# A change to a kernel

A Trainium2 kernel in raw Bass. Each change is traced through the code before it is run; then its result is given, and at the end why.

## The inputs

From the reference program:

~~~python
kernel_name = 'mk_xattn_seq_d2_seqx_r8_1e7703'
~~~

The reference program's inputs, by name, type and shape:

~~~text
x: float32 [32, 64, 256]
ctx_2048: float32 [32, 64, 256]
mask_Bx1xSxS2_ff0: float32 [32, 1, 64, 64]
L0_xattn_ln1_w: float32 [256]
L0_xattn_ln1_b: float32 [256]
L0_xattn_ln2_w: float32 [256]
L0_xattn_ln2_b: float32 [256]
L0_xattn_maa_x: float32 [256]
L0_xattn_maa_w1: float32 [256, 160]
L0_xattn_maa_w2: float32 [5, 32, 256]
L0_xattn_maa_stack: float32 [1, 5, 256]
L0_xattn_time_decay: float32 [256]
L0_xattn_td_w1: float32 [256, 64]
L0_xattn_td_w2: float32 [64, 256]
L0_xattn_u: float32 [32, 8, 1]
L0_xattn_Wr: float32 [256, 256]
L0_xattn_Wk: float32 [256, 256]
L0_xattn_Wv: float32 [256, 256]
L0_xattn_Wg: float32 [256, 256]
L0_xattn_Wo: float32 [256, 256]
L0_xattn_gn_w: float32 [256]
L0_xattn_gn_b: float32 [256]
L0_xattn_ffn_maa_k: float32 [256]
L0_xattn_ffn_maa_r: float32 [256]
L0_xattn_Wfk: float32 [256, 256]
L0_xattn_Wfr: float32 [256, 256]
L0_xattn_Wfv: float32 [256, 256]
L1_xattn_Wq: float32 [256, 256]
L1_xattn_bq: float32 [256]
L1_xattn_Wk: float32 [256, 64]
L1_xattn_bk: float32 [64]
L1_xattn_Wv: float32 [256, 64]
L1_xattn_bv: float32 [64]
L1_xattn_Wo: float32 [256, 256]
L1_xattn_bo: float32 [256]
L1_xattn_gamma: float32 [256]
L1_xattn_beta: float32 [256]
~~~

## The kernel

This version passes the check below. Parts that the changes do not touch are left out, as marked.

~~~python
import concourse.bass as bass
from concourse import mybir
from contextlib import ExitStack
B, L, E, H, S = 32, 64, 256, 32, 8
P = 128
GB = 8
G = B // GB
T = GB * L
NT = T // P
DM, DD = 32, 64
KVH, GR = 8, 4
NST = 16
WEIGHTS = [("w1", 5 * DM), ("td1", DD), ("Wv", E), ("Wk", E), ("Wr", E), ("Wg", E), ("Wo", E), ("Wfk", E),
           ("Wfr", E), ("Wfv", E), ("Q", E), ("K", E), ("V", KVH * S), ("O", E)]
W_AT, W_ALL = {}, 0
for _n, _w in WEIGHTS:
    W_AT[_n] = (W_ALL, _w)
    W_ALL += _w
W_MIX = W_AT["Wv"][0]
W_FIRST = W_AT["Wo"][0]
VECS = ["ln1_w", "ln1_b", "ln2_w", "ln2_b", "maa_x", "st0", "st1", "st2", "st3", "st4", "decay", "u",
        "gn_w", "gn_b", "fk", "fr", "bq", "bk"]
VI = {n: i for i, n in enumerate(VECS)}
C_ID, C_S, C_SUM, C_CEN, NCONST = 0, 1, 9, 10, 11
C_AVG = NCONST * P
C_SPR = C_AVG + H // 2
C_ALL = C_SPR + 2 * P
NPART, PQ = 3, 32
M_G, M_K, NMASK = 0, 4, 8
NSET = 7
NROW = 3 * E + KVH * S
def xattn_kernel(nc, x, ctxT, srows, s0_in, mask, wpack, w2a, w2b, td2, vecs, consts, ones, masks, rows, out):
    f32 = mybir.dt.float32
    bf16 = mybir.dt.bfloat16
    ALU = mybir.AluOpType
    ACT = mybir.ActivationFunctionType
    AX = mybir.AxisListType
    MUL, ADD, SUB, MAX = ALU.mult, ALU.add, ALU.subtract, ALU.max
    es = ExitStack()
    with es:
        def sb(name, shape):
            return es.enter_context(nc.sbuf_tensor(name, shape, f32))
# ... lines 43 to 47 left out
        Ct = sb("Ct", [P, C_ALL])
        mk = sb("mk", [P, NMASK])
        rowt = sb("rowt", [P, NROW])
        qsc = sb("qsc", [P, GR])
        qbi = sb("qbi", [P, 2, GR])
        kbi = sb("kbi", [P, 2, 4])
        onef = sb("onef", [NPART * PQ, 2, P])
        one = es.enter_context(nc.sbuf_tensor("one", [NPART * PQ, 2, P], bf16))
# ... lines 56 to 69 left out
        xs = sb("xs", [P, 2, GB, L + 1])
        sx = sb("sx", [P, 2, GB, L])
        xmx = sb("xmx", [P, 2, GB, L])
        h1a = sb("h1a", [P, T])
        h1b = sb("h1b", [DM, T])
# ... lines 75 to 88 left out
        sq = sb("sq", [P, 2, T])
# ... lines 90 to 93 left out
        cb = sb("cb", [P, 2, GB, L])
        xc = sb("xc", [P, 2, GB, L + 1])
        qd = sb("qd", [P, 2, GB, GR, L])
# ... lines 97 to 101 left out
        x3 = sb("x3", [P, NT, E])
# ... lines 103 to 105 left out
        bank = [es.enter_context(nc.psum_tensor(f"bank{i}", [P, 512], f32)) for i in range(8)]
        def b(i, kind=None):
            if kind == "time":
                return bank[i][:, :].rearrange("p (b l) -> p b l", l=L)
            if kind == "token":
                return bank[i][:, :].rearrange("p (t e) -> p t e", e=E)
            return bank[i][:, :]
        def W(n, kh, a=0, w=None):
            at, width = W_AT[n]
            return Wt[:, kh, at + a:at + a + (width if w is None else w)]
        def vec(n, h):
            return vt[:, h, VI[n]:VI[n] + 1]
        def C(i):
            return Ct[:, i * P:(i + 1) * P]
# ... lines 120 to 122 left out
        vst = [xn[:, :, :].rearrange("p t e -> p (t e)").bitcast(bf16).rearrange("p (q n) -> p q n", n=T),
               xs[:, :, :, :].rearrange("p h b l -> p (h b l)")[:, 0:2 * T].bitcast(bf16).rearrange("p (q n) -> p q n", n=T)]
        def as_time(t):
            return t.rearrange("p (b l) -> p b l", l=L)
        def as_tokens(t):
            return t[:, :, :, :].rearrange("p h b l -> p (h b l)").rearrange("p (t e) -> p t e", e=E)
        def as_tok2(t):
            return t[:, :, :].rearrange("p h n -> p (h n)").rearrange("p (t e) -> p t e", e=E)
        KEY, XA, H1, TD1, TD2, VB, KB, RB, GTB, UB = (
            (2, 3), (0, 1), (0, 1), 2, (3, 0), (1, 2), (3, 0), (1, 2), (3, 0), (1, 2))
        VAL, OTB, VAR, W1B, RGB, SPR, WOB, XB, FKB, FRB, FVB, HTB, QB = (
            6, (4, 5), 7, (4, 5), 7, (6, 7), (4, 5), (6, 7), (4, 5), (6, 7), (4, 5), (6, 7), (4, 5))
        VR, SCB, PTB, OB, RO = (0, 1), (2, 3), (4, 5), 6, 7
        XXX = [(j, h) for h in range(2) for j in (1, 2, 0, 3)] + [(4, 0), (4, 1)]
        BY_DVE = (1, 2)
        def added(n, mine):
            return sum((j in BY_DVE) == mine for j, _ in XXX[:n])
        def sem(n):
            return es.enter_context(nc.semaphore(n))
        ld_x, ld_c, ld_s, ld_m, ld_w, ld_w2, ld_wm, ld_cn, ld_id, ld_one, ld_v, st_out = map(
# ... lines 143 to 152 left out
        a_xs = [sem(f"a_xs{k}") for k in range(2)]
        d_row = [sem(f"d_row{k}") for k in range(2)]
        d_sx = [sem(f"d_sx{k}") for k in range(2)]
        (d_xm0, p_h1, a_h1, p_xx, d_tj, q_xm, p_td1, a_hw, p_td2, a_ew, a_w, p_v, a_v, p_k, a_k, p_r, a_r,
         p_g, a_th, a_hi, d_lo, a_mid, q_lo, ld_vst, d_xm, d_g2, d_z, p_us, d_uv) = map(sem, (
             "d_xm0 p_h1 a_h1 p_xx d_tj q_xm p_td1 a_hw p_td2 a_ew a_w p_v a_v p_k a_k p_r a_r "
             "p_g a_th a_hi d_lo a_mid q_lo ld_vst d_xm d_g2 d_z p_us d_uv").split())
        (p_vr, d_s0, d_a, d_sc, q_pr, p_rd, p_o, a_oc, a_sq) = map(sem, "p_vr d_s0 d_a d_sc q_pr p_rd p_o a_oc a_sq".split())
        (p_var, d_vs, d_vi, a_sd, p_rg, a_rg, p_sp, d_t1, d_t2, d_og, p_wo, d_x1, d_mixc, p_fk, a_rk, a_kk, p_fr, a_tr, p_fv, d_y1,
         d_hid, q_hb, p_hT, a_hT, ld_h, p_q, a_qd, p_K, d_kd, a_kd, p_V, d_V) = map(sem, (
             "p_var d_vs d_vi a_sd p_rg a_rg p_sp d_t1 d_t2 d_og p_wo d_x1 d_mixc p_fk a_rk a_kk p_fr a_tr p_fv d_y1 "
             "d_hid q_hb p_hT a_hT ld_h p_q a_qd p_K d_kd a_kd p_V d_V").split())
        (p_s, d_ms, d_mx, q_dx, a_ex, p_pt, a_pt, p_av, d_ri2, d_on, p_ot, a_ot, p_w1, d_x3, q_fg, q_fb) = map(sem, (
            "p_s d_ms d_mx q_dx a_ex p_pt a_pt p_av d_ri2 d_on p_ot a_ot p_w1 d_x3 q_fg q_fb").split())
        block = es.enter_context(nc.Block())
        @block.sync
        def _(sp):
            def load_x(g):
                sp.dma_start(xt[:, :, :], x[bass.ds(g, 1), :, :, :].rearrange("a p t e -> (a p) t e")).then_inc(ld_x, 16)
            def load_c(g):
                sp.dma_start(ct[:, :, :, :], ctxT[bass.ds(g, 1), :, :, :, :].rearrange("a p h b l -> (a p) h b l")).then_inc(ld_c, 16)
            def load_s(g):
                sp.dma_start(s0t[:, :, :, :], s0_in[bass.ds(g, 1), :, :, :, :].rearrange("a p h b j -> (a p) h b j")).then_inc(ld_s, 16)
            def load_m(g):
                for h in range(2):
                    sp.dma_start(mt[h * L:(h + 1) * L, :, :],
                                 mask[bass.ds(g, 1), :, :, :].rearrange("a l b s -> (a l) b s")).then_inc(ld_m, 16)
            def store(g):
                sp.wait_ge(q_fb, g * NT + NT)
                sp.dma_start(out[bass.ds(g, 1), :, :, :].rearrange("a p t e -> (a p) t e"), x3[:, :, :]).then_inc(st_out, 16)
            def load_h(g):
                sp.dma_start(hid[:, :, :], x[bass.ds(g, 1), :, :, :].rearrange("a p t e -> (a p) t e")).then_inc(ld_h, 16)
            def gather_parts(g):
                sp.wait_ge(d_xm, g * 4 + 4)
                sp.wait_ge(q_xm, g * 6 + 6)
                for i, ready in enumerate((a_hi, a_mid, q_lo)):
                    sp.wait_ge(ready, g * 2 + 2)
                    if i == 0:
                        sp.wait_ge(p_xT[0], g * 2 + 2)
                    for h in range(2):
                        for e in range(2):
                            at = PQ * i + 16 * e
                            sp.dma_start(vst[h][at:at + 16, :, :], part[i][e::2, h * T:(h + 1) * T]).then_inc(ld_vst, 16)
# ... lines 196 to 259 left out
            def add_mixes(g, first, end):
                for n in range(first, end):
                    j, h = XXX[n]
                    if j in BY_DVE:
                        continue
                    pool.wait_ge(d_tj, g * 10 + n + 1)
                    pool.wait_ge(p_g, g * 2)
                    eng.tensor_tensor(xm[j][:, h, :, :], tj[:, n % 2, :, :], xs[:, h, :, 1:L + 1], ADD).then_inc(q_xm, 1)
            def last_part(g):
                pool.wait_ge(q_xm, g * 6 + 6)
                pool.wait_ge(d_xm, g * 4 + 4)
                for h in range(2):
                    pool.wait_ge(a_mid, g * 2 + h + 1)
                    cut = slice(h * T, (h + 1) * T)
                    eng.tensor_tensor(part[2][:, cut], rest[:, h, :], part[1][:, cut], SUB).then_inc(q_lo, 1)
            def read_state(g, t):
                pool.wait_ge(d_sc, g * NST + t + 1)
                if t == 0:
                    pool.wait_ge(a_r, g * 2 + 2)
                    pool.wait_ge(p_rd, g * NST)
                if t >= 2:
                    pool.wait_ge(p_rd, g * NST + t - 1)
                eng.tensor_tensor(pr[:, t % 2, :, :], Sr[:, t % 3, :, :], rT[:, t // 8, :, :], MUL).then_inc(q_pr, 1)
            def less_max(g, t):
                pool.wait_ge(d_mx, g * NST + t + 1)
                if t >= 2:
                    pool.wait_ge(a_ex, g * NST + t - 1)
                eng.tensor_tensor(dx[:, t % 2, :, :], sc[:, t % 2, :, :],
                                  nmx[:, t % 3, :].unsqueeze(2).to_broadcast([P, 8, L]), ADD).then_inc(q_dx, 1)
            def residual(g):
                pool.wait_ge(d_hid, g * 2 + 2)
                pool.wait_ge(p_hT, g * 2 + 2)
                eng.tensor_tensor(hid[:, :, :], hid[:, :, :], rowt[:, 0:E].unsqueeze(1).to_broadcast([P, NT, E]), ADD).then_inc(q_hb, 1)
            def finish(g, tiles=range(NT)):
                for t in tiles:
                    pool.wait_ge(a_xn[2], g * NT + t + 1)
                    eng.tensor_tensor(x3[:, t, :], x3[:, t, :], rowt[:, E:2 * E], MUL).then_inc(q_fg, 1)
                    pool.wait_ge(q_fg, g * NT + t + 1)
                    eng.tensor_tensor(x3[:, t, :], x3[:, t, :], rowt[:, 2 * E:3 * E], ADD).then_inc(q_fb, 1)
            def part_one(a, c, f):
                if a is not None:
                    add_mixes(a, 0, 6)
                if c is not None:
                    rstd(1, c)
                if a is not None:
                    add_mixes(a, 6, 10)
                if f is not None:
                    rstd(2, f)
                if a is not None:
                    last_part(a)
                    rstd(0, a + 1)
                if f is not None:
                    finish(f)
                if c is not None:
                    residual(c)
            def part_two(r, a):
                for t in range(NST):
                    if r is not None:
                        read_state(r, t)
                    if a is not None:
                        less_max(a, t)
# ... lines 321 to 337 left out
        def _(act):
# ... lines 339 to 345 left out
            def norm(k, g, dst, src, tiles=range(NT), ready=None):
                act.wait_ge(q_nm[k], g + 1 if ready is None else ready)
                for t in tiles:
                    eng.activation(dst[:, t, :], src[:, t, :], ACT.Identity, bias=rs[k][:, 3, t:t + 1],
                                   scale=rs[k][:, 1, t:t + 1]).then_inc(a_xn[k], 1)
            def affine(k, g, dst, banks):
                for h in range(2):
                    act.wait_ge(p_xT[k], g * 2 + h + 1)
                    eng.activation(dst[:, h, :, 1:L + 1], b(banks[h], "time"), ACT.Identity, bias=vec(f"ln{k + 1}_b", h),
                                   scale=vec(f"ln{k + 1}_w", h)).then_inc(a_xs[k], 1)
            def copies(g, made, sig, banks, dst):
                for h in range(2):
                    act.wait_ge(made, g * 2 + h + 1)
                    eng.activation(dst[:, h, :, :], b(banks[h], "time"), ACT.Copy).then_inc(sig, 1)
            def half_out(g, h):
                act.wait_ge(p_o, g * 2 + h + 1)
                if h == 0:
                    act.wait_ge(p_fv, g * 2)
                eng.activation(oc[:, h, :], b(RO), ACT.Copy).then_inc(a_oc, 1)
                eng.activation(sq[:, h, :], b(RO), ACT.Square).then_inc(a_sq, 1)
            def exps(g, t):
                act.wait_ge(q_dx, g * NST + t + 1)
                if t >= 2:
                    act.wait_ge(p_pt, g * NST + t - 1)
                eng.activation(ex[:, t % 2, :, :], dx[:, t % 2, :, :], ACT.Exp).then_inc(a_ex, 1)
            def probs(g, t):
                act.wait_ge(p_pt, g * NST + t + 1)
                if t >= 2:
                    act.wait_ge(p_av, g * NST + t - 1)
                eng.activation(PTs[:, t % 2, :, :], b(PTB[t % 2], "time"), ACT.Copy).then_inc(a_pt, 1)
            def turned_half(f, c, o):
                act.wait_ge(p_ot, f * 2 + c + 1)
                eng.activation(cb[:, :, 4 * c:4 * c + 4, :],
                               bank[o][:, :].rearrange("p (b g l) -> p g b l", b=4, g=2), ACT.Copy).then_inc(a_ot, 1)
            def value_parts(a):
                act.wait_ge(p_vr, a * NST)
                act.wait_ge(d_uv, a * 2)
                for h in range(2):
                    act.wait_ge(p_v, a * 2 + h + 1)
                    if h == 0:
                        act.wait_ge(d_tj, a * 10 + 10)
                    cut = slice(h * T, (h + 1) * T)
                    eng.activation(part[0][:, cut], b(VB[h]), ACT.Copy).then_inc(a_hi, 1)
                    eng.activation(vT[:, h, :, :], b(VB[h], "time"), ACT.Copy).then_inc(a_v, 1)
            def decays(a):
                act.wait_ge(d_sc, a * NST)
                for h in range(2):
                    act.wait_ge(p_td2, a * 2 + h + 1)
                    eng.activation(ew[:, h, :, :], b(TD2[h], "time"), ACT.Exp, bias=vec("decay", h)).then_inc(a_ew, 1)
                    act.wait_ge(a_ew, a * 2 + h + 1)
                    eng.activation(wS[:, h, :, 1:L], ew[:, h, :, 0:L - 1], ACT.Exp, scale=-1.0).then_inc(a_w, 1)
            def part_one(a, c, f):
                if c is not None:
                    half_out(c, 1)
                if a is not None:
                    act.wait_ge(d_xm0, a * 2)
                    act.wait_ge(q_xm, a * 6)
                    act.wait_ge(d_xm, a * 4)
                    act.wait_ge(p_vr, a * NST)
                    affine(0, a, xs, XA)
                if f is not None:
                    act.wait_ge(p_q, (f + 1) * 2)
                    for h in range(2):
                        turned_half(f, h, OTB[h])
                if c is not None:
                    act.wait_ge(d_vi, c + 1)
                    act.wait_ge(p_rg, c)
                    eng.activation(rg[:, :, :], vi[:, :, :], ACT.Sqrt).then_inc(a_sd, 1)
                if c is not None:
                    act.wait_ge(p_s, c * NST)
                    act.wait_ge(p_K, c * 2 + 2)
                    for i in range(4):
                        eng.activation(kd[:, 1, :, i, :], b(KEY[1], "time"), ACT.Identity, bias=kbi[:, 1, i:i + 1],
                                       scale=mk[:, M_K + i:M_K + i + 1]).then_inc(a_kd, 1)
                if a is not None:
                    act.wait_ge(p_h1, a * 2 + 1)
                    act.wait_ge(p_td2, a * 2)
                    eng.activation(h1a[:, :], b(H1[0]), ACT.Tanh).then_inc(a_h1, 1)
                    act.wait_ge(p_h1, a * 2 + 2)
                    eng.activation(h1b[:, :], bank[H1[1]][0:DM, :], ACT.Tanh).then_inc(a_h1, 1)
                if c is not None:
                    act.wait_ge(p_rg, c + 1)
                    if f is not None:
                        act.wait_ge(p_w1, f * 2 + 2)
                    eng.activation(cb[0:H, 0, :, :], bank[RGB][0:H, :].rearrange("p (b l) -> p b l", l=L), ACT.Copy).then_inc(a_rg, 1)
                if c is not None:
                    act.wait_ge(d_og, c * 2 + 2)
                    norm(1, c, as_tok2(oc), hid)
                if a is not None:
                    act.wait_ge(p_td1, a + 1)
                    act.wait_ge(p_xx, a * 10 + 8)
                    eng.activation(hw, bank[TD1][0:DD, :], ACT.Tanh).then_inc(a_hw, 1)
                if c is not None:
                    affine(1, c, xc, XB)
# ... lines 440 to 469 left out
                if c is not None:
                    act.wait_ge(p_fv, c * 2 + 2)
                    for h in range(2):
                        act.wait_ge(p_hT, c * 2 + h + 1)
                        eng.activation(cb[:, h, :, :], b(HTB[h], "time"), ACT.Copy).then_inc(a_hT, 1)
                if a is not None:
                    act.wait_ge(d_g2, a * 2)
                    for h in range(2):
                        act.wait_ge(p_g, a * 2 + h + 1)
                        eng.activation(thg[:, h, :], b(GTB[h]), ACT.Tanh, scale=0.5).then_inc(a_th, 1)
                if c is not None:
                    act.wait_ge(p_s, c * NST)
                    for h in range(2):
                        act.wait_ge(p_q, c * 2 + h + 1)
                        for i in range(GR):
                            eng.activation(qd[:, h, :, i, :], b(QB[h], "time"), ACT.Identity, bias=qbi[:, h, i:i + 1],
                                           scale=qsc[:, i:i + 1]).then_inc(a_qd, 1)
            def part_two(r, a):
                for t in range(NST):
                    if a is not None:
                        if t >= 2:
                            probs(a, t - 2)
                    if r is not None and t == 9:
                        half_out(r, 0)
                    if a is not None:
                        exps(a, t)
                    if r is None and t == NST - 3:
                        act.wait_ge(p_q, G * 2)
                        turned_half(a, 0, 0)
                    if r is not None and 10 <= t < 10 + NT:
                        if t == 10:
                            act.wait_ge(p_vr, r * NST + 8)
                        norm(0, r + 1, xn, xt, [t - 10])
                if a is not None:
                    for t in range(NST - 2, NST):
                        probs(a, t)
# ... lines 506 to 521 left out
        def _(dve):
            eng = nc.vector
            def statistics(k, g, src, tiles=range(NT), ready=None):
                for t in tiles:
                    if ready is not None and t % 2 == 0:
                        dve.wait_ge(ready, g * 2 + t // 2 + 1)
                    eng.bn_stats(stats[k][:, t, :], src[:, t, :]).then_inc(d_bn[k], 1)
            def moments(k, g, tiles=range(NT)):
                dve.wait_ge(d_bn[k], g * NT + tiles[-1] + 1)
                if k < 2:
                    dve.wait_ge(q_nm[k], g)
                eng.tensor_copy(marks[:, k:k + 1], stats[k][:, tiles[-1], 0:1])
                for t in tiles:
                    eng.bn_aggr(mv[k][:, t, :], stats[k][:, t, :]).then_inc(d_mv[k], 1)
            def next_moments(g):
                dve.wait_ge(ld_x, g * 16 + 16)
                statistics(0, g, xt)
                moments(0, g)
            def shifts(k, g, dst, src, row):
                eng.tensor_copy(src[:, :, :, 0], srow[:, row, bass.ds(g, 1), :, :].rearrange("p a h b -> p (a h) b")).then_inc(d_row[k], 1)
                for h in range(2):
                    dve.wait_ge(a_xs[k], g * 2 + h + 1)
                    dve.wait_ge(d_row[k], g + 1)
                    eng.tensor_tensor(dst[:, h, :, :], src[:, h, :, 0:L], src[:, h, :, 1:L + 1], SUB).then_inc(d_sx[k], 1)
            def mix(k, g, h, dst, shifted, src, name, sig):
                dve.wait_ge(d_sx[k], g * 2 + h + 1)
                eng.scalar_tensor_tensor(dst, shifted[:, h, :, :], vec(name, h), src[:, h, :, 1:L + 1], MUL, ADD).then_inc(sig, 1)
            def scaled_shifts(g, first, end):
                for n in range(first, end):
                    j, h = XXX[n]
                    dve.wait_ge(p_xx, g * 10 + n + 1)
                    if n >= 2:
                        mine = XXX[n - 2][0] in BY_DVE
                        dve.wait_ge(d_xm if mine else q_xm, g * (4 if mine else 6) + added(n - 1, mine))
                    eng.scalar_tensor_tensor(tj[:, n % 2, :, :], b(n % 4, "time"), vec(f"st{j}", h), sx[:, h, :, :],
                                             ADD, MUL).then_inc(d_tj, 1)
                    if j in BY_DVE:
                        dve.wait_ge(d_tj, g * 10 + n + 1)
                        dve.wait_ge(p_g, g * 2)
                        eng.tensor_tensor(xm[j][:, h, :, :], tj[:, n % 2, :, :], xs[:, h, :, 1:L + 1], ADD).then_inc(d_xm, 1)
            def recur(g, t):
                h, j = divmod(t, 8)
                n = g * NST + t
                eng.tensor_copy(aS[:, t % 2, :, 0], s0t[:, h, :, j]).then_inc(d_s0, 1)
                dve.wait_ge(p_vr, n + 1)
                eng.tensor_tensor(aS[:, t % 2, :, 1:L], b(t % 2, "time")[:, :, 0:L - 1], kT[:, h, :, 0:L - 1], MUL).then_inc(d_a, 1)
                if t == 0:
                    dve.wait_ge(a_w, g * 2 + 2)
                    dve.wait_ge(q_pr, g * NST)
                if t >= 3:
                    dve.wait_ge(q_pr, n - 2)
                dve.wait_ge(d_a, n + 1)
                dve.wait_ge(d_s0, n + 1)
                fl = "p b l -> p (b l)"
                eng.tensor_tensor_scan(Sr[:, t % 3, :, :].rearrange(fl), wS[:, h, :, :].rearrange(fl),
                                       aS[:, t % 2, :, :].rearrange(fl), 0.0, MUL, ADD).then_inc(d_sc, 1)
            def maxima(g, t):
                n = g * NST + t
                dve.wait_ge(p_s, n + 1)
                if t == 0:
                    dve.wait_ge(ld_m, g * 32 + 32)
                if t >= 2:
                    dve.wait_ge(q_dx, n - 1)
                eng.tensor_tensor(sc[:, t % 2, :, :], b(SCB[t % 2], "time"),
                                  mt[:, t // 2, :].unsqueeze(1).to_broadcast([P, 8, L]), ADD).then_inc(d_ms, 1)
                dve.wait_ge(d_ms, n + 1)
                if t >= 3:
                    dve.wait_ge(q_dx, n - 2)
                eng.tensor_reduce(nmx[:, t % 3, :], sc[:, t % 2, :, :], AX.X, MAX, negate=True).then_inc(d_mx, 1)
            def averages(g, t):
                n = g * NST + t
                dve.wait_ge(p_av, n + 1)
                o = bank[OB][:, 0:8 * (S + 1)].rearrange("p (k d) -> p k d", d=S + 1)
                eng.reciprocal(ri2[:, t % 2, :], o[:, :, S]).then_inc(d_ri2, 1)
                dve.wait_ge(d_ri2, n + 1)
                eng.tensor_tensor(On[:, t // 2, t % 2, :, :], o[:, :, 0:S],
                                  ri2[:, t % 2, :].unsqueeze(2).to_broadcast([P, 8, S]), MUL).then_inc(d_on, 1)
            def residual(g, c, o):
                dve.wait_ge(p_w1, g * 2 + c + 1)
                dve.wait_ge(q_hb, g + 1)
                eng.tensor_tensor(x3[:, 2 * c:2 * c + 2, :], b(o, "token"), hid[:, 2 * c:2 * c + 2, :], ADD).then_inc(d_x3, 1)
            def finish(g):
                dve.wait_ge(ld_c, min_c(g))
                for c in range(2):
                    residual(g, c, W1B[c])
            def min_c(g):
                return G * 16 if isinstance(g, int) else (g + 2) * 16
            def part_one(a, c, f):
                if a is not None:
                    dve.wait_ge(p_vr, a * NST)
                    shifts(0, a, sx, xs, 1)
                    dve.wait_ge(p_us, a * 2)
                    dve.wait_ge(a_w, a * 2)
                    for h in range(2):
                        mix(0, a, h, xmx[:, h, :, :], sx, xs, "maa_x", d_xm0)
                if c is not None:
                    dve.wait_ge(p_var, c + 1)
                    eng.tensor_scalar(vs[:, :, :], bank[VAR][:, 0:NT * H].rearrange("p (t k) -> p t k", k=H), 1e-5, None, ADD).then_inc(d_vs, 1)
                    dve.wait_ge(d_vs, c + 1)
                    dve.wait_ge(a_sd, c)
                    eng.reciprocal(vi[:, :, :], vs[:, :, :]).then_inc(d_vi, 1)
                    dve.wait_ge(p_s, c * NST)
                    dve.wait_ge(p_K, c * 2 + 1)
                    for i in range(4):
                        eng.tensor_scalar(kd[:, 0, :, i, :], b(KEY[0], "time"), mk[:, M_K + i:M_K + i + 1], kbi[:, 0, i:i + 1],
                                          MUL, ADD).then_inc(d_kd, 1)
                if c is not None:
                    dve.wait_ge(p_V, c + 1)
                    for i in range(2):
                        for k in range(2):
# ... lines 632 to 639 left out
                if c is not None:
# ... lines 641 to 644 left out
                    for h in range(2):
                        dve.wait_ge(d_t1, c * 2 + h + 1)
                        eng.tensor_scalar(oc[:, h, :], oc[:, h, :], gnh[:, h, 0:1], gnh[:, h, 1:2], MUL, ADD).then_inc(d_t2, 1)
                    for h in range(2):
                        dve.wait_ge(d_t2, c * 2 + h + 1)
                        eng.tensor_tensor(sq[:, h, :], g2[:, h, :], oc[:, h, :], MUL).then_inc(d_og, 1)
                if a is not None:
                    scaled_shifts(a, 2, 6)
                if c is not None:
                    dve.wait_ge(ld_h, c * 16 + 16)
                    for i in range(2):
                        dve.wait_ge(p_wo, c * 2 + i + 1)
                        eng.tensor_tensor(hid[:, 2 * i:2 * i + 2, :], b(WOB[i], "token"), hid[:, 2 * i:2 * i + 2, :], ADD).then_inc(d_x1, 1)
                        statistics(1, c, hid, (2 * i, 2 * i + 1), d_x1)
                    moments(1, c)
                if a is not None:
                    scaled_shifts(a, 6, 10)
                if c is not None:
                    shifts(1, c, cb, xc, 0)
                    for h in range(2):
                        mix(1, c, h, oc[:, h, :].rearrange("p (b l) -> p b l", l=L), cb, xc, "fk", d_mixc)
                    for h in range(2):
                        mix(1, c, h, sq[:, h, :].rearrange("p (b l) -> p b l", l=L), cb, xc, "fr", d_mixc)
                if f is not None:
                    statistics(2, f, x3, ready=d_x3)
                    moments(2, f)
                if a is not None:
                    for h in range(2):
# ... lines 673 to 675 left out
                        eng.tensor_tensor(rest[:, h, :], vT[:, h, :, :].rearrange("p b l -> p (b l)"),
                                          part[0][:, h * T:(h + 1) * T], SUB).then_inc(d_lo, 1)
                    next_moments(a + 1)
                if c is not None:
                    for i in range(2):
                        dve.wait_ge(a_tr, c * 2 + i + 1)
                        dve.wait_ge(p_fv, c * 2 + i + 1)
                        eng.scalar_tensor_tensor(sq[:, i, :], oc[:, i, :], 1.0, b(FVB[i]), ADD, MUL).then_inc(d_y1, 1)
                        dve.wait_ge(d_y1, c * 2 + i + 1)
                        dve.wait_ge(a_xn[1], c * NT + 2 * i + 2)
                        eng.scalar_tensor_tensor(hid[:, 2 * i:2 * i + 2, :], sq[:, i, :].rearrange("p (t e) -> p t e", e=E), 0.5,
                                                 hid[:, 2 * i:2 * i + 2, :], MUL, ADD).then_inc(d_hid, 1)
                if a is not None:
                    dve.wait_ge(a_w, a * 2 + 2)
                    for h in range(2):
                        dve.wait_ge(a_r, a * 2 + h + 1)
                        dve.wait_ge(a_k, a * 2 + h + 1)
                        eng.scalar_tensor_tensor(zt[:, h, :, :], rT[:, h, :, :], vec("u", h), kT[:, h, :, :], MUL, MUL).then_inc(d_z, 1)
                if a is not None:
                    for h in range(2):
                        dve.wait_ge(a_th, a * 2 + h + 1)
                        eng.scalar_tensor_tensor(g2[:, h, :], thg[:, h, :], 1.0, b(GTB[h]), ADD, MUL).then_inc(d_g2, 1)
                    for h in range(2):
                        dve.wait_ge(p_us, a * 2 + h + 1)
                        dve.wait_ge(a_v, a * 2 + h + 1)
                        dve.wait_ge(q_lo, a * 2 + h + 1)
                        eng.tensor_tensor(uv[:, h, :], b(UB[h]), vT[:, h, :, :].rearrange("p b l -> p (b l)"), MUL).then_inc(d_uv, 1)
                    dve.wait_ge(ld_s, a * 16 + 16)
            def part_two(r, a):
                for t in range(NST):
                    if a is not None and t >= 4:
                        averages(a, t - 4)
                    if r is not None:
                        recur(r, t)
                    if a is not None:
                        maxima(a, t)
                    if r is None and t == NST - 1:
                        dve.wait_ge(st_out, a * 16)
                        residual(a, 0, 1)
                        statistics(2, a, x3, (0, 1), d_x3)
                        moments(2, a, (0, 1))
                if a is not None:
                    for t in range(NST - 4, NST):
                        averages(a, t)
            eng.memset(wS[:, :, :, 0], 0.0).then_inc(d_const, 1)
            eng.memset(Vd[:, :, :, :, :], 0.0).then_inc(d_const, 1)
            eng.memset(mhalf[:, :], -0.5).then_inc(d_const, 1)
# ... lines 723 to 727 left out
            dve.wait_ge(d_const, NSET)
            eng.tensor_scalar(qsc[:, :], mk[:, M_G:M_G + 4], float(S) ** -0.5, None, MUL).then_inc(d_set, 1)
            dve.wait_ge(d_set, 1)
            for h in range(2):
                eng.tensor_scalar(qbi[:, h, :], qsc[:, :], vec("bq", h), None, MUL).then_inc(d_set, 1)
                eng.tensor_scalar(kbi[:, h, :], mk[:, M_K:M_K + 4], vec("bk", h), None, MUL).then_inc(d_set, 1)
            eng.tensor_scalar(gnh[:, :, :], vt[:, :, VI["gn_w"]:VI["gn_w"] + 2], 0.5, None, MUL).then_inc(d_set, 1)
            for i in range(2):
                eng.memset(Vd[i * L:(i + 1) * L, :, :, i, S], 1.0).then_inc(d_set, 1)
# ... lines 737 to 742 left out
            part_two(1, 0)
            with dve.Fori(2, G) as g:
                part_one(g, g - 1, g - 2)
                part_two(g, g - 1)
            part_one(None, G - 1, G - 2)
            part_two(None, G - 1)
            residual(G - 1, 1, 2)
            statistics(2, G - 1, x3, (2, 3), d_x3)
            moments(2, G - 1, (2, 3))
        @block.tensor
        def _(pe):
            mm = nc.tensor.matmul
            def turn(g, src, banks, sig, ready, count=NT):
                for t in range(NT):
                    if (t + 1) * count % NT == 0:
                        pe.wait_ge(ready, g * count + (t + 1) * count // NT)
                    elif t == 0 or t * count % NT == 0:
                        pe.wait_ge(ready, g * count + t * count // NT + 1)
                    for h in range(2):
                        i = nc.tensor.transpose(bank[banks[h]][:, t * P:(t + 1) * P], src[:, t, h * P:(h + 1) * P], C(C_ID))
                        if t == NT - 1:
                            i.then_inc(sig, 1)
            def channels(o, lhs, rhs, sig, m=None):
                for kh in range(2):
                    i = mm(o, lhs(kh), rhs(kh), start=(kh == 0), stop=(kh == 1))
                i.then_inc(sig, 1)
            def full(o, name, src, h, sig):
                channels(b(o, "time"), lambda kh: W(name, kh, h * P, P), lambda kh: src[:, kh, :, :], sig)
            def tokens(o, lhs, name, sig):
                for t in range(2):
                    for kh in range(2):
                        i = mm(b(o, "token")[:, t, :], lhs(t, kh), W(name, kh), start=(kh == 0), stop=(kh == 1))
                i.then_inc(sig, 1)
            def small_products(g, first, end):
                for n in range(first, end):
                    j, h = XXX[n]
                    if n >= 4:
                        pe.wait_ge(d_tj, g * 10 + n - 3)
                    q = slice(DM * j, DM * j + DM)
                    w, a = (w2at[q, h * P:h * P + P], h1a[q, :]) if j < 4 else (w2bt[:, h * P:h * P + P], h1b[:, :])
                    mm(b(n % 4), w, a, start=True, stop=True).then_inc(p_xx, 1)
            def spread(g, t):
                if t == 0:
                    pe.wait_ge(d_g2, g * 2 + 2)
                elif t == 1:
                    pe.wait_ge(d_uv, g * 2 + 1)
                else:
                    pe.wait_ge(d_a, g * NST + t - 1)
                if t == 0:
                    pe.wait_ge(d_one, 1)
                    pe.wait_ge(ld_vst, g * 192 + 192)
                h, j = divmod(t, 8)
                mm(b(t % 2), one[:, j % 2, :], vst[h][0:NPART * PQ, j // 2, :], start=True, stop=True).then_inc(p_vr, 1)
            def gather(g, t):
                h, j = divmod(t, 8)
                if j == 0:
                    pe.wait_ge(d_uv, g * 2 + h + 1)
                    if h == 0:
                        pe.wait_ge(a_hT, g * 2)
                    else:
                        pe.wait_ge(a_sq, g * 2 + 1)
                    mm(b(RO), C(C_CEN), uv[:, h, :], start=True, stop=False)
                pe.wait_ge(q_pr, g * NST + t + 1)
# ... lines 806 to 810 left out
            def scores(g, t, r):
                bb, h = divmod(t, 2)
                if t == 0:
                    if r is not None:
                        pe.wait_ge(d_uv, r * 2 + 2)
                        pe.wait_ge(d_g2, r * 2 + 2)
                    pe.wait_ge(a_qd, g * 8 + 4)
                    pe.wait_ge(d_kd, g * 4 + 4)
                    pe.wait_ge(a_kd, g * 4 + 4)
                if t == 1:
                    pe.wait_ge(a_qd, g * 8 + 8)
                if t >= 2:
                    pe.wait_ge(d_ms, g * NST + t - 1)
                for i in range(2):
                    m = mm(bank[SCB[t % 2]][:, 256 * i:256 * i + 256], qd[:, h, bb, 2 * i:2 * i + 2, :].rearrange("p g l -> p (g l)"),
                           kd[:, h, bb, :, :].rearrange("p k s -> p (k s)"), start=True, stop=True)
                m.then_inc(p_s, 1)
            def turn_probs(g, t):
                pe.wait_ge(a_ex, g * NST + t + 1)
                if t >= 2:
                    pe.wait_ge(a_pt, g * NST + t - 1)
                for i in range(4):
                    m = nc.tensor.transpose(bank[PTB[t % 2]][:, i * P:(i + 1) * P],
                                            ex[:, t % 2, 2 * i:2 * i + 2, :].rearrange("p k s -> p (k s)"), C(C_ID))
                m.then_inc(p_pt, 1)
            def values(g, t):
                bb, h = divmod(t, 2)
                pe.wait_ge(a_pt, g * NST + t + 1)
                if t == 0:
                    pe.wait_ge(d_V, g * 4 + 4)
                if t >= 1:
                    pe.wait_ge(d_on, g * NST + t)
                for i in range(4):
                    m = mm(bank[OB][:, 18 * i:18 * i + 18], PTs[:, t % 2, 2 * i:2 * i + 2, :].rearrange("p k s -> p (k s)"),
                           Vd[:, bb, 2 * h + i % 2, :, :].rearrange("p x d -> p (x d)"), start=True, stop=True)
                m.then_inc(p_av, 1)
            def turn_half(g, c, o):
                pe.wait_ge(d_on, g * NST + NST // 2 * (c + 1))
                for i in range(4):
                    m = nc.tensor.transpose(bank[o][:, i * P:(i + 1) * P],
                                            On[:, 4 * c + i, :, :, :].rearrange("p h k d -> p (h k d)"), C(C_ID))
                m.then_inc(p_ot, 1)
            def project_half(g, c, o):
                pe.wait_ge(a_ot, g * 2 + c + 1)
                tokens(o, lambda t, gp: cb[:, gp, 4 * c + 2 * t:4 * c + 2 * t + 2, :].rearrange("p b l -> p (b l)"), "O", p_w1)
            def turn_output(g):
                pe.wait_ge(a_pt, g * NST + NST)
                for c in range(2):
                    turn_half(g, c, OTB[c])
            def project_output(g):
                for c in range(2):
                    project_half(g, c, W1B[c])
            def tok(src, c):
                return lambda t, kh: src[:, kh, (2 * c + t) * P:(2 * c + t + 1) * P]
            def turn_input(g):
                pe.wait_ge(d_a, g * NST)
                turn(g, xn, XA, p_xT[0], a_xn[0])
            def keys(g, h, a):
                pe.wait_ge(ld_c, g * 16 + 16)
                if a is None:
                    pe.wait_ge(ld_w2, 16)
                else:
                    pe.wait_ge(d_ms, (a + 1) * NST)
                channels(b(KEY[h], "time"), lambda kh: W("K", kh, h * P, P), lambda kh: ct[:, kh, :, :], p_K)
            def part_one(a, c, f):
                if c is not None:
                    if f is not None:
                        pe.wait_ge(d_on, (f + 1) * NST)
                    for t in range(NT):
                        for kh in range(2):
                            i = mm(bank[VAL][:, t * KVH * S:(t + 1) * KVH * S],
                                   ct[:, kh, 2 * t:2 * t + 2, :].rearrange("p b l -> p (b l)"), W("V", kh), start=(kh == 0), stop=(kh == 1))
                    i.then_inc(p_V, 1)
                if f is not None:
                    turn_output(f)
                if c is not None:
                    pe.wait_ge(a_sq, c * 2 + 2)
                    for t in range(NT):
                        for h in range(2):
                            at = t * H + h * H // 2
                            i = mm(bank[VAR][:, at:at + H // 2], sq[:, h, t * P:(t + 1) * P], Ct[:, C_AVG:C_AVG + H // 2],
                                   start=True, stop=True)
                    i.then_inc(p_var, 1)
                if a is not None:
                    pe.wait_ge(d_xm0, a * 2 + 2)
                    pe.wait_ge(a_xs[0], a * 2 + 2)
                    if c is None:
                        pe.wait_ge(ld_wm, 16)
                    channels(b(H1[0], "time"), lambda kh: W("w1", kh, 0, P), lambda kh: xmx[:, kh, :, :], p_h1)
                    channels(as_time(bank[H1[1]][0:DM, :]), lambda kh: W("w1", kh, P, DM), lambda kh: xmx[:, kh, :, :], p_h1)
                if f is not None:
                    project_output(f)
                if c is not None:
                    pe.wait_ge(a_sd, c + 1)
                    for t in range(NT):
                        i = nc.tensor.transpose(bank[RGB][0:H, t * P:(t + 1) * P], rg[:, t, :], C(C_ID))
# ... lines 907 to 912 left out
                if c is not None:
                    pe.wait_ge(a_rg, c + 1)
                    pe.wait_ge(d_V, c * 4 + 4)
                    for h in range(2):
                        mm(b(SPR[h], "time"), Ct[0:H, C_SPR + h * P:C_SPR + (h + 1) * P], cb[0:H, 0, :, :],
# ... lines 918 to 990 left out
            def part_two(r, a):
                for t in range(NST + 3):
                    if t < NST:
                        if r is not None:
                            spread(r, t)
                        if a is not None:
                            scores(a, t, r)
                    elif r is not None:
                        if t == NST:
                            turn_input(r + 1)
                        else:
                            keys(r, t - NST - 1, a)
                    if r is not None and 2 <= t < NST + 2:
                        gather(r, t - 2)
                    if a is not None and 2 <= t < NST + 2:
                        turn_probs(a, t - 2)
                    if a is not None and t >= 3:
                        values(a, t - 3)
                    if r is None and t == NST - 4:
                        turn_half(a, 0, 0)
                    if r is None and t == NST - 2:
                        project_half(a, 0, 1)
# ... lines 1013 to 1049 left out
def kernel(**inputs):
# ... lines 1051 to 1057 left out
    def halves(w):
        return w.reshape(2, P, -1).transpose(1, 0, 2)
# ... lines 1060 to 1090 left out
    args = [nc.dram_tensor(k, t.shape, my.dt.from_np(t.dtype), kind="ExternalInput").ap() for k, t in arrays.items()]
    out = nc.dram_tensor("out", (G, P, NT, E), my.dt.from_np(np.dtype("float32")), kind="ExternalOutput").ap()
# ... lines 1093 to 1096 left out
~~~

## The check

Each version is built for the chip and then run in the instruction-level simulator with its race detector on. The run must end, and the outputs must be finite and agree with the reference within bounds. A version can fail by a data race, a semaphore race, a deadlock, NaN or inf, wrong values, a read of memory that it has not written, or a refusal by the build. The simulator fills memory that was never written with NaN and refuses most reads of bytes that still belong to an earlier tile. The race detector takes semaphore waits and drains, with what follows from them, as order. Queue order serves between TensorE's matmuls and transposes, except in the row-tile case below; on another engine it does not order a compute instruction's write after an earlier compute instruction's read, whatever the distance. It also counts as data races, when nothing orders them, two engines on one PSUM bank and 32-partition quadrant, reads included; two matmuls from different row tiles of one tiling mode into one bank and quadrant; and two Pool instructions in which different Q7 cores both read or both write the same 16 partitions, the cores being counted from each operand's start partition. A wait on an engine's compute instruction covers its earlier compute instructions. Most reads of SBUF or PSUM bytes last written under another tensor's name are refused, padding included.

## Change 1, to the kernel above

~~~diff
--- before.py
+++ after.py
@@ -133,7 +133,7 @@
         VAL, OTB, VAR, W1B, RGB, SPR, WOB, XB, FKB, FRB, FVB, HTB, QB = (
             6, (4, 5), 7, (4, 5), 7, (6, 7), (4, 5), (6, 7), (4, 5), (6, 7), (4, 5), (6, 7), (4, 5))
         VR, SCB, PTB, OB, RO = (0, 1), (2, 3), (4, 5), 6, 7
-        XXX = [(j, h) for h in range(2) for j in (1, 2, 0, 3)] + [(4, 0), (4, 1)]
+        XXX = [(1, 0), (2, 0), (0, 0), (3, 0), (1, 1), (0, 1), (2, 1), (3, 1), (4, 0), (4, 1)]
         BY_DVE = (1, 2)
         def added(n, mine):
             return sum((j in BY_DVE) == mine for j, _ in XXX[:n])
@@ -159,9 +159,9 @@
              "p_g a_th a_hi d_lo a_mid q_lo ld_vst d_xm d_g2 d_z p_us d_uv").split())
         (p_vr, d_s0, d_a, d_sc, q_pr, p_rd, p_o, a_oc, a_sq) = map(sem, "p_vr d_s0 d_a d_sc q_pr p_rd p_o a_oc a_sq".split())
         (p_var, d_vs, d_vi, a_sd, p_rg, a_rg, p_sp, d_t1, d_t2, d_og, p_wo, d_x1, d_mixc, p_fk, a_rk, a_kk, p_fr, a_tr, p_fv, d_y1,
-         d_hid, q_hb, p_hT, a_hT, ld_h, p_q, a_qd, p_K, d_kd, a_kd, p_V, d_V) = map(sem, (
+         d_hid, q_hb, p_hT, a_hT, ld_h, p_q, a_qd, d_qd, p_K, d_kd, a_kd, p_V, d_V) = map(sem, (
              "p_var d_vs d_vi a_sd p_rg a_rg p_sp d_t1 d_t2 d_og p_wo d_x1 d_mixc p_fk a_rk a_kk p_fr a_tr p_fv d_y1 "
-             "d_hid q_hb p_hT a_hT ld_h p_q a_qd p_K d_kd a_kd p_V d_V").split())
+             "d_hid q_hb p_hT a_hT ld_h p_q a_qd d_qd p_K d_kd a_kd p_V d_V").split())
         (p_s, d_ms, d_mx, q_dx, a_ex, p_pt, a_pt, p_av, d_ri2, d_on, p_ot, a_ot, p_w1, d_x3, q_fg, q_fb) = map(sem, (
             "p_s d_ms d_mx q_dx a_ex p_pt a_pt p_av d_ri2 d_on p_ot a_ot p_w1 d_x3 q_fg q_fb").split())
         block = es.enter_context(nc.Block())
@@ -411,23 +411,23 @@
                     act.wait_ge(d_vi, c + 1)
                     act.wait_ge(p_rg, c)
                     eng.activation(rg[:, :, :], vi[:, :, :], ACT.Sqrt).then_inc(a_sd, 1)
+                if a is not None:
+                    act.wait_ge(p_h1, a * 2 + 1)
+                    act.wait_ge(p_td2, a * 2)
+                    eng.activation(h1a[:, :], b(H1[0]), ACT.Tanh).then_inc(a_h1, 1)
+                    act.wait_ge(p_h1, a * 2 + 2)
+                    eng.activation(h1b[:, :], bank[H1[1]][0:DM, :], ACT.Tanh).then_inc(a_h1, 1)
+                if c is not None:
+                    act.wait_ge(p_rg, c + 1)
+                    if f is not None:
+                        act.wait_ge(p_w1, f * 2 + 2)
+                    eng.activation(cb[0:H, 0, :, :], bank[RGB][0:H, :].rearrange("p (b l) -> p b l", l=L), ACT.Copy).then_inc(a_rg, 1)
                 if c is not None:
                     act.wait_ge(p_s, c * NST)
                     act.wait_ge(p_K, c * 2 + 2)
                     for i in range(4):
                         eng.activation(kd[:, 1, :, i, :], b(KEY[1], "time"), ACT.Identity, bias=kbi[:, 1, i:i + 1],
                                        scale=mk[:, M_K + i:M_K + i + 1]).then_inc(a_kd, 1)
-                if a is not None:
-                    act.wait_ge(p_h1, a * 2 + 1)
-                    act.wait_ge(p_td2, a * 2)
-                    eng.activation(h1a[:, :], b(H1[0]), ACT.Tanh).then_inc(a_h1, 1)
-                    act.wait_ge(p_h1, a * 2 + 2)
-                    eng.activation(h1b[:, :], bank[H1[1]][0:DM, :], ACT.Tanh).then_inc(a_h1, 1)
-                if c is not None:
-                    act.wait_ge(p_rg, c + 1)
-                    if f is not None:
-                        act.wait_ge(p_w1, f * 2 + 2)
-                    eng.activation(cb[0:H, 0, :, :], bank[RGB][0:H, :].rearrange("p (b l) -> p b l", l=L), ACT.Copy).then_inc(a_rg, 1)
                 if c is not None:
                     act.wait_ge(d_og, c * 2 + 2)
                     norm(1, c, as_tok2(oc), hid)
@@ -481,7 +481,7 @@
                     act.wait_ge(p_s, c * NST)
                     for h in range(2):
                         act.wait_ge(p_q, c * 2 + h + 1)
-                        for i in range(GR):
+                        for i in range(GR) if h == 1 else (0, 1):
                             eng.activation(qd[:, h, :, i, :], b(QB[h], "time"), ACT.Identity, bias=qbi[:, h, i:i + 1],
                                            scale=qsc[:, i:i + 1]).then_inc(a_qd, 1)
             def part_two(r, a):
@@ -537,12 +537,12 @@
                 dve.wait_ge(ld_x, g * 16 + 16)
                 statistics(0, g, xt)
                 moments(0, g)
-            def shifts(k, g, dst, src, row):
+            def state_row(k, g, src, row):
                 eng.tensor_copy(src[:, :, :, 0], srow[:, row, bass.ds(g, 1), :, :].rearrange("p a h b -> p (a h) b")).then_inc(d_row[k], 1)
-                for h in range(2):
-                    dve.wait_ge(a_xs[k], g * 2 + h + 1)
-                    dve.wait_ge(d_row[k], g + 1)
-                    eng.tensor_tensor(dst[:, h, :, :], src[:, h, :, 0:L], src[:, h, :, 1:L + 1], SUB).then_inc(d_sx[k], 1)
+            def shift(k, g, h, dst, src):
+                dve.wait_ge(a_xs[k], g * 2 + h + 1)
+                dve.wait_ge(d_row[k], g + 1)
+                eng.tensor_tensor(dst[:, h, :, :], src[:, h, :, 0:L], src[:, h, :, 1:L + 1], SUB).then_inc(d_sx[k], 1)
             def mix(k, g, h, dst, shifted, src, name, sig):
                 dve.wait_ge(d_sx[k], g * 2 + h + 1)
                 eng.scalar_tensor_tensor(dst, shifted[:, h, :, :], vec(name, h), src[:, h, :, 1:L + 1], MUL, ADD).then_inc(sig, 1)
@@ -606,13 +606,20 @@
                     residual(g, c, W1B[c])
             def min_c(g):
                 return G * 16 if isinstance(g, int) else (g + 2) * 16
+            def queries(g):
+                dve.wait_ge(p_s, g * NST)
+                dve.wait_ge(p_q, g * 2 + 1)
+                for i in (2, 3):
+                    eng.tensor_scalar(qd[:, 0, :, i, :], b(QB[0], "time"), qsc[:, i:i + 1], qbi[:, 0, i:i + 1],
+                                      MUL, ADD).then_inc(d_qd, 1)
             def part_one(a, c, f):
                 if a is not None:
                     dve.wait_ge(p_vr, a * NST)
-                    shifts(0, a, sx, xs, 1)
+                    state_row(0, a, xs, 1)
                     dve.wait_ge(p_us, a * 2)
                     dve.wait_ge(a_w, a * 2)
                     for h in range(2):
+                        shift(0, a, h, sx, xs)
                         mix(0, a, h, xmx[:, h, :, :], sx, xs, "maa_x", d_xm0)
                 if c is not None:
                     dve.wait_ge(p_var, c + 1)
@@ -660,8 +667,9 @@
                 if a is not None:
                     scaled_shifts(a, 6, 10)
                 if c is not None:
-                    shifts(1, c, cb, xc, 0)
-                    for h in range(2):
+                    state_row(1, c, xc, 0)
+                    for h in range(2):
+                        shift(1, c, h, cb, xc)
                         mix(1, c, h, oc[:, h, :].rearrange("p (b l) -> p b l", l=L), cb, xc, "fk", d_mixc)
                     for h in range(2):
                         mix(1, c, h, sq[:, h, :].rearrange("p (b l) -> p b l", l=L), cb, xc, "fr", d_mixc)
@@ -695,6 +703,9 @@
                     for h in range(2):
                         dve.wait_ge(a_th, a * 2 + h + 1)
                         eng.scalar_tensor_tensor(g2[:, h, :], thg[:, h, :], 1.0, b(GTB[h]), ADD, MUL).then_inc(d_g2, 1)
+                if c is not None:
+                    queries(c)
+                if a is not None:
                     for h in range(2):
                         dve.wait_ge(p_us, a * 2 + h + 1)
                         dve.wait_ge(a_v, a * 2 + h + 1)
@@ -709,11 +720,6 @@
                         recur(r, t)
                     if a is not None:
                         maxima(a, t)
-                    if r is None and t == NST - 1:
-                        dve.wait_ge(st_out, a * 16)
-                        residual(a, 0, 1)
-                        statistics(2, a, x3, (0, 1), d_x3)
-                        moments(2, a, (0, 1))
                 if a is not None:
                     for t in range(NST - 4, NST):
                         averages(a, t)
@@ -746,6 +752,10 @@
                 part_two(g, g - 1)
             part_one(None, G - 1, G - 2)
             part_two(None, G - 1)
+            dve.wait_ge(st_out, (G - 1) * 16)
+            residual(G - 1, 0, 1)
+            statistics(2, G - 1, x3, (0, 1), d_x3)
+            moments(2, G - 1, (0, 1))
             residual(G - 1, 1, 2)
             statistics(2, G - 1, x3, (2, 3), d_x3)
             moments(2, G - 1, (2, 3))
@@ -814,11 +824,12 @@
                     if r is not None:
                         pe.wait_ge(d_uv, r * 2 + 2)
                         pe.wait_ge(d_g2, r * 2 + 2)
-                    pe.wait_ge(a_qd, g * 8 + 4)
+                    pe.wait_ge(a_qd, g * 6 + 2)
+                    pe.wait_ge(d_qd, g * 2 + 2)
                     pe.wait_ge(d_kd, g * 4 + 4)
                     pe.wait_ge(a_kd, g * 4 + 4)
                 if t == 1:
-                    pe.wait_ge(a_qd, g * 8 + 8)
+                    pe.wait_ge(a_qd, g * 6 + 6)
                 if t >= 2:
                     pe.wait_ge(d_ms, g * NST + t - 1)
                 for i in range(2):
@@ -874,6 +885,14 @@
                 channels(b(KEY[h], "time"), lambda kh: W("K", kh, h * P, P), lambda kh: ct[:, kh, :, :], p_K)
             def part_one(a, c, f):
                 if c is not None:
+                    pe.wait_ge(a_sq, c * 2 + 2)
+                    for t in range(NT):
+                        for h in range(2):
+                            at = t * H + h * H // 2
+                            i = mm(bank[VAR][:, at:at + H // 2], sq[:, h, t * P:(t + 1) * P], Ct[:, C_AVG:C_AVG + H // 2],
+                                   start=True, stop=True)
+                    i.then_inc(p_var, 1)
+                if c is not None:
                     if f is not None:
                         pe.wait_ge(d_on, (f + 1) * NST)
                     for t in range(NT):
@@ -883,21 +902,16 @@
                     i.then_inc(p_V, 1)
                 if f is not None:
                     turn_output(f)
-                if c is not None:
-                    pe.wait_ge(a_sq, c * 2 + 2)
-                    for t in range(NT):
-                        for h in range(2):
-                            at = t * H + h * H // 2
-                            i = mm(bank[VAR][:, at:at + H // 2], sq[:, h, t * P:(t + 1) * P], Ct[:, C_AVG:C_AVG + H // 2],
-                                   start=True, stop=True)
-                    i.then_inc(p_var, 1)
-                if a is not None:
-                    pe.wait_ge(d_xm0, a * 2 + 2)
+                if a is not None:
                     pe.wait_ge(a_xs[0], a * 2 + 2)
                     if c is None:
                         pe.wait_ge(ld_wm, 16)
-                    channels(b(H1[0], "time"), lambda kh: W("w1", kh, 0, P), lambda kh: xmx[:, kh, :, :], p_h1)
-                    channels(as_time(bank[H1[1]][0:DM, :]), lambda kh: W("w1", kh, P, DM), lambda kh: xmx[:, kh, :, :], p_h1)
+                    for kh in range(2):
+                        pe.wait_ge(d_xm0, a * 2 + kh + 1)
+                        i = mm(b(H1[0], "time"), W("w1", kh, 0, P), xmx[:, kh, :, :], start=(kh == 0), stop=(kh == 1))
+                        o = mm(as_time(bank[H1[1]][0:DM, :]), W("w1", kh, P, DM), xmx[:, kh, :, :], start=(kh == 0), stop=(kh == 1))
+                    i.then_inc(p_h1, 1)
+                    o.then_inc(p_h1, 1)
                 if f is not None:
                     project_output(f)
                 if c is not None:
~~~

### Trace

1. Hunks in order.
   - `XXX` becomes an explicit list, swapping n=5 and n=6 (touches `tj`, banks n%4, `d_tj`, `d_xm`, `q_xm`).
   - A semaphore `d_qd` is added.
   - ScalarE `part_one`: the `kd[:, 1]` block (bank 3, `a_kd`) moves behind both Tanh and the `RGB` copy.
   - ScalarE `qd` for h=0 shrinks to i=0,1 (bank 4, `a_qd` 8 to 6 per group).
   - `shifts` splits into `state_row` and `shift`, interleaved with `mix`.
   - New DVE `queries` (bank 4, `qd[:, 0, :, 2:4]`, `d_qd`), called after `g2`.
   - The tail `residual` of tiles 0,1 leaves `part_two` and follows it.
   - `scores` counts change.
   - PE `p_var` moves ahead of the `VAL` matmuls, and the H1 groups in banks 0 and 1 are interleaved per kh.

2. `XXX`. The new owners by n are D, D, P, P, D, P, D, P, P, P, still 4 on DVE and 6 on Pool. Does any count now name the wrong item? DVE order is (1,0),(2,0),(1,1),(2,1) and Pool order is (0,0),(3,0),(0,1),(3,1),(4,0),(4,1), both as before, so counts on `d_xm` and `q_xm` keep their meaning. For slot n%2:
   - n=4 reuses n=2: `added(3, False)` is 1, right.
   - n=6 reuses n=4: `added(5, True)` is 3, right.
   - n=7 reuses n=5: `added(6, False)` is 3, right.
   - n=9 reuses n=7: `added(8, False)` is 4, right.

   Can it lock? Pool now handles n=5 in `add_mixes(a, 0, 6)`, which DVE feeds in `scaled_shifts(a, 2, 6)`. `rstd(1, c)` comes after that on Pool, and `moments(1, c)` after it on DVE. No cycle appears.

3. Matmul row tiles. `small_products` uses rows 32j for j < 4, and bank n%4. With n=5 on j=0 and n=1 on j=2 in bank 1, `pe.wait_ge(d_tj, g * 10 + n - 3)` makes n=5 wait for `d_tj` of n=1. That read of bank 1 follows the n=1 matmul, so the row tiles are ordered.

4. `kd[:, 1]` moves behind `a_h1` and `a_rg`. It reads bank 3, and `small_products` at n=3 writes bank 3. Previously a wait on `a_h1` covered that read, because a wait on an engine's compute instruction covers its earlier compute instructions; now it does not. Whether PE waits for `a_kd` before n=3 lies in the left-out lines of `part_one`, so this stays an open suspicion. `scores` does wait for `a_kd` itself.

   The move makes no printed cycle: `p_K` comes from `keys` in the preceding part, and the h1 and `RGB` inputs do not need `a_kd` in the printed lines.

5. The split of `shifts`. For h=0, `shift` waits for `a_xs[k]` at g*2+1 and `d_row[k]` at g+1, then `mix` waits for `d_sx[k]` at g*2+1. For h=1 both counts are g*2+2. In group 0, with k=0, the waits are `d_row` 1, `a_xs` 1 then 2, `d_sx` 1 then 2. For k=0 the waits on `p_us` and `a_w` now also precede the shift, which only adds order. The second `mix` set (`fr`) still follows both shifts. Every increment has one producer.

6. H1 on PE. Loop trips: kh=0 waits `d_xm0` at a*2+1 and starts both groups; kh=1 waits a*2+2 and stops both. Do two open groups clear each other? Their banks are 0 and 1, and the Trainium skill's PSUM page confines a `first_mm` clear to the bank containing the output, so neither disturbs the other. `p_h1` still rises by 2, both increments after the kh=1 products.

7. `p_var` moves ahead of `p_V`. It waits `a_sq` at c*2+2. On ScalarE `half_out` issues Copy and then Square from bank 7 (`RO`), so reaching that count covers both reads of bank 7 before `VAR`, also bank 7, is written. The `d_on` wait still stands in front of the `VAL` matmuls on bank 6.

8. Tail. `st_out` is still waited at (G-1)*16=48, then `residual(G - 1, 0, 1)` reads bank 1 after `p_w1` at (G-1)*2+1. `averages` no longer sits behind it. Nothing on PE in the printed tail needs `d_x3`, so the delay locks nothing there.

9. `qd` counts. ScalarE gives 2 for h=0 and 4 for h=1, total 6. `scores` at t=0 asks g*6+2 and `d_qd` g*2+2, and at t=1 asks g*6+6. For g=0 that is 2, 2 and 6; for g=3 it is 20, 8 and 24. All are reachable. The WAR on `qd` is held by `dve.wait_ge(p_s, g * NST)`. Operands are legal: one PSUM tensor input and two fp32 `[P, 1]` scalars. `qsc` and `qbi` are written by DVE at setup; the waits between are partly left out.

10. The bank behind `queries`. `QB` is the last entry of the tuple, (4, 5), so `b(QB[0], "time")` is bank 4 over all 128 partitions. Two engines now read it:
   - ScalarE: `act.wait_ge(p_q, c * 2 + h + 1)` with h=0, then two Identity activations from bank 4.
   - DVE: `dve.wait_ge(p_q, g * 2 + 1)`, then two `tensor_scalar` from bank 4.

   Both are released by the same PE increment. The question is whether something else separates them.

11. Testing for order. Before `queries`, the latest wait DVE has on ScalarE is `a_th` at a*2+2 when `a` is present; on ScalarE the Tanh on `GTB` comes before the `qd` block, so that wait does not cover the `qd` reads. In the other direction, ScalarE's `qd` block waits only for `p_s` and `p_q`; its earlier wait `d_g2` at a*2 concerns the preceding group. Nothing waits for `a_qd` on DVE, and nothing waits for `d_qd` on ScalarE. `scores` joins both only afterwards. In `part_one(None, G - 1, G - 2)` even the `a_th` wait is absent. So no printed line orders ScalarE's two reads of bank 4 against DVE's two, in any group.

12. Does read against read matter? The PSUM page of the Trainium skill says that two engines on one bank and quadrant at once raise `PSUM_COLLISION`, ScalarE read with VectorE read included, whether the bytes coincide or not. The check counts that as a data race. The destinations `qd[:, 0, :, 0:2]` and `[2:4]` are disjoint, but the source bank is shared. By contrast `kd` was split by bank: DVE takes `KEY[0]`=2 and ScalarE `KEY[1]`=3.

13. Weighing. The bank 4 conflict follows from printed lines in every group and does not depend on timing, since the detector takes only waits as order. The bank 3 matter in step 4 is merely possible and would be the same class. Counts, tail and H1 close. The forecast is a data race: ScalarE and DVE reading PSUM bank 4 with nothing between them.

Verdict before the run: it fails with a data race (chance of passing: 4 in 100).

### Result

The version failed with a data race.

~~~text
PsumBankConflict: PSUM bank conflict (core 0): Activation READ(bank4) and the earlier DVE READ(bank4) both use PSUM bank 4, partitions 0-31, and nothing orders them: the earlier instruction is DVE instruction #183 and engine Activation is only synchronized with DVE instructions through #177.
Prior Instruction I-2023 : DVE TensorScalarPtr out=[dt.float32@qd_set+192:[[4096, 128], [256, 8], [1, 64]]] in=[dt.float32@bank4_set:[[512, 128], [1, 512]], dt.float32@qsc_set+3:[[4, 128], [1, 1]], dt.float32@qbi_set+3:[[8, 128], [1, 1]]] op0=AluOpType.mult reverse0=False op1=AluOpType.add reverse1=False apply_transpose=False is_tensor_scalar_addr=False is_scalar_tensor_tensor=False is_tensor_tensor_scan=False negate_second_output=False  update:S[d_qd]++1
Current Instruction I-1037 : ACT Activation wait:S[p_q]>=1 out=[dt.float32@qd_set:[[4096, 128], [256, 8], [1, 64]]] in=[dt.float32@bank4_set:[[512, 128], [1, 512]], dt.float32@qbi_set:[[8, 128], [1, 1]], dt.float32@qsc_set:[[4, 128], [1, 1]], 0] func=ActivationFunctionType.Identity  update:S[a_qd]++1
~~~

## Trying a fix

Steps 10 to 12 found this fault: instruction #183 is the DVE read of `bank4` incrementing `d_qd`; Activation, released by `p_q` at 1, is synchronized only through #177. A repair can order the two readers; `queries` can wait for ScalarE's two `a_qd` increments.

~~~diff
--- before.py
+++ after.py
@@ -610,4 +610,5 @@
                 dve.wait_ge(p_s, g * NST)
                 dve.wait_ge(p_q, g * 2 + 1)
+                dve.wait_ge(a_qd, g * 6 + 2)
                 for i in (2, 3):
                     eng.tensor_scalar(qd[:, 0, :, i, :], b(QB[0], "time"), qsc[:, i:i + 1], qbi[:, 0, i:i + 1],
~~~

ScalarE adds six to `a_qd` per group, two of them for bank 4, so `g * 6 + 2` orders both its reads before DVE's. The later four follow the counted ones, and `scores` already uses that count. ScalarE's `qd` block needs nothing that DVE issues after `queries` in the printed lines, so a cycle is unlikely. The bank 3 matter of step 4 remains the main risk, although the run passed the first group's products there without complaint. Chance of passing: 86 in 100.

The patched version passed the check.

The patched version passed: with `dve.wait_ge(a_qd, g * 6 + 2)` in place no data race or deadlock was reported; it was not run on a chip. The wait cures the fault and keeps the split of `qd`, but gives up the overlap of the two engines' bank 4 reads. The forecast's "the run passed the first group's products there" was a guess resting on left-out lines; the pass settles bank 3 for the check.

## Why change 1 failed

The rule is the check's: two engines on one bank and quadrant must be ordered, reads included; the Trainium skill's PSUM page carries it too. Before the change ScalarE alone read `QB[0]` at this stage, so nothing had to be ordered. A chip would be harmed where the reads overlap: that page reports mostly wrong data. An overlap on a chip was not run.

The trace in hindsight. Steps 10 to 12 decided it and hold. Step 13 says "the detector takes only waits as order"; the check also takes drains, and queue order between TensorE's matmuls and transposes, except in the row-tile case. Neither orders ScalarE against DVE here, so the finding stands. Step 4's "Previously a wait on `a_h1` covered that read" rests on left-out PE lines. Its open doubt over `kd[:, 1]` and bank 3 is settled for the check: the patched version keeps that move and passes. The new `XXX`, split shifts, interleaved H1 products, earlier `p_var`, moved tail and `qd` counts also stand in the patched version, as steps 2, 3 and 5 to 9 expected.

To carry over. When a change divides the reading of one PSUM bank between ScalarE and VectorE, check that a wait orders the two engines on that bank and quadrant: disjoint destinations and a shared producer wait do not, even for two reads.
